# A change to a kernel

A Trainium2 kernel in raw Bass. Each change is traced through the code before it is run; then its result is given, and at the end why.

## The inputs

From the reference program:

~~~python
kernel_name = 'mk_recurrent_d1_jaxref_r8_0afde5'
~~~

The reference program's inputs, by name, type and shape:

~~~text
L0_attn_x: float32 [32, 256, 128]
L0_attn_ln1_w: float32 [128]
L0_attn_ln1_b: float32 [128]
L0_attn_ln2_w: float32 [128]
L0_attn_ln2_b: float32 [128]
L0_attn_time_decay: float32 [128]
L0_attn_time_first: float32 [128]
L0_attn_tmk: float32 [128]
L0_attn_tmv: float32 [128]
L0_attn_tmr: float32 [128]
L0_attn_att_kw: float32 [128, 128]
L0_attn_att_vw: float32 [128, 128]
L0_attn_att_rw: float32 [128, 128]
L0_attn_att_ow: float32 [128, 128]
L0_attn_f_tmk: float32 [128]
L0_attn_f_tmr: float32 [128]
L0_attn_f_kw: float32 [512, 128]
L0_attn_f_rw: float32 [128, 128]
L0_attn_f_vw: float32 [128, 512]
L0_ffn_gate_w: float32 [8, 128]
L0_ffn_shared_gate: float32 [256, 128]
L0_ffn_shared_up: float32 [256, 128]
L0_ffn_shared_down: float32 [128, 256]
L0_ffn_r_gate: float32 [8, 256, 128]
L0_ffn_r_up: float32 [8, 256, 128]
L0_ffn_r_down: float32 [8, 128, 256]
~~~

## The kernel

This version passes the check below. Parts that the changes do not touch are left out, as marked.

~~~python
import concourse.bass as bass
from concourse import mybir
from contextlib import ExitStack
BATCH, SEQ, CH = 32, 256, 128
TOKENS = BATCH * SEQ
P = 128
CHUNK = 512
BPC = CHUNK // SEQ
TPC = CHUNK // P
CHUNKS = TOKENS // CHUNK
TILES = TOKENS // P
FFN = 512
FQ = FFN // P
EXPERTS = 8
EF = 256
EQ = EF // P
GROUP = 4
GT = GROUP * TPC
XTILES = TILES + EXPERTS - 1
XROW = CH + 4
EXW = 2 * EF + EQ * CH
NOWHERE = 1 << 20
EPS = 1e-5
NEG = -1e38
NXS, NEW, NXH, NHX, AHEAD = 12, 5, 8, 3, 4
(V_G1, V_B1, V_G2, V_B2, V_DECAY, V_FIRST, V_TMK, V_TMV, V_TMR, V_FTMK, V_FTMR, V_W) = range(12)
NVEC = 11
K_ID, K_TRI, K_ONE, K_E8, K_CAP, K_TILE, K_TOK = 0, 128, 256, 384, 392, 456, 536
NCST = K_TOK + TILES
EARLY, LATE = 14, 16
E_STEP = 6
def plan():
    steps = [[[] for _ in range(8)] for _ in range(CHUNKS + 2)]
    shared = [("S", m, q) for m in range(EARLY) for q in range(2)] + [("D", EARLY - 1, 0)]
    for k in range(8):
        steps[0][k].append(shared.pop(0))
    for i in range(1, E_STEP):
        for k in (0, 2, 4, 6):
            steps[i][k].append(shared.pop(0))
    steps[E_STEP][0] += shared
    slots = [("E", n) for n in range(-2, XTILES + 2)]
    steps[E_STEP][0] += slots[:2]
    slots = slots[2:]
    width = 9
    for n, slot in enumerate(slots):
        place = n * 8 * width // len(slots)
        steps[E_STEP + place // 8][place % 8].append(slot)
    late = [("S", m, q) for m in range(EARLY, LATE) for q in range(2)] + [("D", LATE - 1, 0)]
    for k, item in zip((0, 1, 2, 3, 4), late):
        steps[CHUNKS][k].append(item)
    for c in range(6):
        steps[CHUNKS - 1][c + 2].append(("Z", c))
    for c in range(6, CHUNKS - 3):
        steps[CHUNKS][c - 6].append(("Z", c))
    for c in range(CHUNKS - 3, CHUNKS + 1):
        steps[CHUNKS + 1][0].append(("Z", c))
    return steps
PLAN = plan()
def program(nc, x, vecs, cst, att_w, f_kw, f_vw, gate_w, sh_up, sh_dn, ex_w, out):
    f32, i32 = mybir.dt.float32, mybir.dt.int32
    ALU, ACT, AX = mybir.AluOpType, mybir.ActivationFunctionType, mybir.AxisListType
    xs_dram = nc.dram_tensor("tokens_by_expert", [XTILES * P, XROW], f32, kind="Internal").ap()
    routed_dram = nc.dram_tensor("routed_out", [TOKENS, CH], f32, kind="Internal").ap()
    ctx = ExitStack()
    with ctx:
        def sb(name, width, dt=f32):
            return ctx.enter_context(nc.sbuf_tensor(name, [P, width], dt))
        def sem(name):
            return ctx.enter_context(nc.semaphore(name))
        def bank(name):
            return ctx.enter_context(nc.psum_tensor(name, [P, CHUNK], f32))
        XN = sb("xn", TILES * XROW)
        XT = sb("xt", TOKENS)
        VEC = sb("vectors", 12)
        CST = sb("consts", NCST)
        ATT = sb("att", 5 * CH)
        FKW = sb("fkw", FFN)
        FVW = sb("fvw", FQ * CH)
        GW = sb("gw", EXPERTS)
        SUP = sb("sup", 2 * EF)
        SDN = sb("sdn", EQ * CH)
        PAD = sb("pad_row", XROW)
        R2 = sb("r2", TILES)
        POS = sb("pos", TILES, i32)
        ET = sb("expert_of_tile", 80, i32)
        NH = sb("minus_half", TILES)
        XI = [sb(f"xi{u}", CHUNK) for u in range(4)]
        BS = [sb(f"bs{u}", TPC * 6) for u in range(2)]
        MV = sb("mv", TILES * 2)
        NM, VE, RS, NB, V2 = (sb(n, TILES) for n in ("nm", "ve", "rs", "nb", "v2"))
        MX, POSF = sb("mx", TILES), sb("posf", TILES)
        RT = sb("rt", 8 * EXPERTS)
        Z1, D1 = sb("z1", CHUNK), sb("d1", CHUNK)
        H1 = sb("h1", BPC * (SEQ + 1))
        XK, XV, XR = sb("xk", CHUNK), sb("xv", CHUNK), sb("xr", CHUNK)
        PP, E1, E2, EV = (sb(n, BPC * (SEQ + 1)) for n in ("pp", "e1", "e2", "ev"))
        BA = sb("bb_aa", 2 * BPC * (SEQ + 1))
        BB, AA = (BA[:, k * BPC * (SEQ + 1):(k + 1) * BPC * (SEQ + 1)] for k in range(2))
        DN, TV = sb("den_num", 2 * CHUNK), sb("tanh_d_and_value", 2 * CHUNK)
        (DEN, NUM), (TT, N2) = ((t[:, 0:CHUNK], t[:, CHUNK:2 * CHUNK]) for t in (DN, TV))
        DD, LQ = sb("dd", CHUNK), sb("lq", CHUNK)
        TR, RW = sb("tr", CHUNK), sb("rw", CHUNK)
        X2, Z2 = sb("x2", CHUNK), sb("z2", CHUNK)
# ... lines 104 to 106 left out
        TF, UU = sb("tf", CHUNK), D2
        RK = sb("rk", 2 * CHUNK)
        KK = sb("kk", FQ * CHUNK)
        CAND, OH, CUM = (KK[:, k * TILES * EXPERTS:(k + 1) * TILES * EXPERTS] for k in range(3))
        TG = [sb(f"tg{q}", CHUNK) for q in range(EQ)]
        HS = [sb(f"hs{u}", EQ * CHUNK) for u in range(2)]
        XS = [sb(f"xs{u}", XROW) for u in range(NXS)]
        EW = [sb(f"ew{u}", EXW) for u in range(NEW)]
        XH = [sb(f"xh{u}", P + CH) for u in range(NXH)]
        PX = [sb(f"px{u}", EF) for u in range(2)]
        HX = [sb(f"hx{u}", EF) for u in range(NHX)]
        RR = [EW[u][:, 0:CHUNK] for u in range(4)]
        BK, BV = bank("bank_k"), bank("bank_v")
        FA, FB = bank("bank_fa"), bank("bank_fb")
        FBA = (FB, FA)
        BO = bank("bank_out")
        RING = [bank(f"bank_ring{u}") for u in range(3)]
        GU, BX = RING[0:2], RING[2]
        s_w = sem("vectors_constants_router_loaded")
        s_wa = sem("attention_and_shared_weights_loaded")
        s_fill = sem("xs_dram_filled")
        s_pad = sem("pad_row_made")
# ... lines 129 to 135 left out
        s_xn, s_xnt, s_xt = sem("xn_made"), sem("xn_transposed"), sem("xt_made")
        s_v2, s_r2 = sem("xn_variance"), sem("r2")
        s_w0, s_w1 = sem("decay_exp"), sem("decay_negated")
        s_lg, s_rt, s_oh, s_rm = sem("logits"), sem("routing_chain"), sem("routing_side_chain"), sem("routing_prefix")
        s_sc = sem("scores_made")
        s_sct = [sem(f"rows_of_chunk{c}_scattered") for c in range(CHUNKS)]
        s_z1, s_z1t, s_h1, s_d1, s_mix = sem("z1"), sem("z1_transposed"), sem("h1"), sem("d1"), sem("mixed")
# ... lines 143 to 165 left out
        s_out = [sem(f"out_stored{u}") for u in range(4)]
        ident = CST[:, K_ID:K_ID + P]
        def vec(n):
            return VEC[:, n:n + 1]
        def tiles(ap):
            return ap.rearrange("p (j c) -> p j c", j=TPC)
        def batches(ap):
            return ap.rearrange("p (b t) -> p b t", b=BPC)
        def now(t):
            return t[:, :].rearrange("p (b t) -> p b t", b=BPC)[:, :, 1:SEQ + 1]
        def before(t):
            return t[:, :].rearrange("p (b t) -> p b t", b=BPC)[:, :, 0:SEQ]
        def per_tile(ap):
            return ap.unsqueeze(2).to_broadcast([P, TPC, CH])
        def part(t, c, w):
            return t[:, c * w:(c + 1) * w]
        rows_of_xn = XN[:, :].rearrange("p (n c) -> p n c", c=XROW)
        def xn(c):
            return rows_of_xn[:, c * TPC:(c + 1) * TPC, 0:CH]
        def xn_tile(t):
            return XN[:, t * XROW:t * XROW + CH]
        def stats(t, a, b):
            v = t[:, 2 * a:2 * b].rearrange("p (j s) -> p s j", s=2)
            return v[:, 0, :], v[:, 1, :]
        def rows(dram, c):
            return dram[c * CHUNK:(c + 1) * CHUNK, :].rearrange("(j p) c -> p j c", p=P)
        RT_CHOSEN = 4 * (CHUNKS // GROUP)
        RT_COUNTED = RT_CHOSEN + EXPERTS + 1
        RT_PLACED = RT_COUNTED + 12
        RT_DONE = RT_PLACED + 2
        def sent(n):
            return sum(1 for m in range(2, n) if m % NXH == n % NXH)
        def ring(k):
            return RING[k % 3]
# ... lines 200 to 205 left out
        def settle(eng):
            eng.sem_inc(s_settled, 1)
        @block.sync
        def _(sp):
            def load_x(c):
                if c >= 4:
                    sp.wait_ge(s_xn, c - 3)
                sp.dma_start(tiles(XI[c % 4][:, :]), rows(x, c)).then_inc(s_xi[c % 4], 16)
# ... lines 214 to 248 left out
            def load_final_routed(c):
                if c >= 4:
                    sp.wait_ge(s_fy, c - 3)
                sp.dma_start(tiles(RR[c % 4]), rows(routed_dram, c)).then_inc(s_fr_in[c % 4], 16)
            def store(c):
                sp.wait_ge(s_fo, c + 1)
                sp.dma_start(rows(out, c), xn(c)).then_inc(s_out[c % 4], 16)
# ... lines 256 to 272 left out
        def _(pe):
            def first_transpose(c):
                pe.wait_ge(s_xn, c + 1)
                if c >= 2:
                    pe.wait_ge(s_xt, c - 1)
                b = (BO, BV)[c % 2]
                for j in range(TPC):
                    last = nc.tensor.transpose(part(b, j, P), xn_tile(c * TPC + j), ident)
                last.then_inc(s_xnt, 1)
            def logits(c):
                pe.wait_ge(s_xt, c + 1)
                g = c // GROUP
                if c % GROUP == 0 and g > 1:
                    pe.wait_ge(s_rt, 4 * (g - 2) + 2)
                for j in range(TPC):
                    t = c * TPC + j
                    last = nc.tensor.matmul(part(FBA[g % 2], t % GT, EXPERTS), part(XT, t, P), GW[:, :],
                                            start=True, stop=True)
                last.then_inc(s_lg, 1)
            def routing_prefix():
                pe.wait_ge(s_rt, RT_COUNTED)
                nc.tensor.matmul(FB[:, 0:EXPERTS], CST[:, K_TRI:K_TRI + P], RT[:, 0:EXPERTS], start=True, stop=True)
                nc.tensor.matmul(FB[:, EXPERTS:2 * EXPERTS], CST[:, K_ONE:K_ONE + P], RT[:, 0:EXPERTS],
                                 start=True, stop=True).then_inc(s_rm, 1)
            def z1_transpose(c):
                pe.wait_ge(s_z1, c + 1)
                if c > 0:
                    pe.wait_ge(s_d, c)
                for j in range(TPC):
                    last = nc.tensor.transpose(part(BK, j, P), part(Z1, j, P), ident)
                last.then_inc(s_z1t, 1)
            def key_value(c):
                pe.wait_ge(s_mix, 3 * c + 1)
                nc.tensor.matmul(BK[:, :], part(ATT, 0, CH), XK[:, :], start=True, stop=True).then_inc(s_k, 1)
                pe.wait_ge(s_mix, 3 * c + 2)
                if c > 0:
                    pe.wait_ge(s_n2, c)
                else:
                    pe.wait_ge(s_xt, CHUNKS)
                nc.tensor.matmul(BV[:, :], part(ATT, 1, CH), XV[:, :], start=True, stop=True).then_inc(s_v, 1)
            def receptance(c):
                pe.wait_ge(s_mix, 3 * c + 3)
                if c > 1:
                    pe.wait_ge(s_rk, 4 * c - 5)
                elif c > 0:
                    pe.wait_ge(s_tr, c)
                else:
                    pe.wait_ge(s_rt, RT_CHOSEN - 2)
                nc.tensor.matmul(FA[:, :], part(ATT, 2, CH), XR[:, :], start=True, stop=True).then_inc(s_r, 1)
            def attention_out(c):
                pe.wait_ge(s_rw, c + 1)
                if c > 0:
                    pe.wait_ge(s_rk, 4 * c)
                else:
                    pe.wait_ge(s_rt, RT_DONE)
                for j in range(TPC):
                    last = nc.tensor.matmul(part(FB, j, CH), part(RW, j, P), part(ATT, 3, CH), start=True, stop=True)
                last.then_inc(s_att, 1)
# ... lines 331 to 340 left out
            def ffn_key(c, q):
# ... lines 342 to 344 left out
                elif q == 1:
                    pe.wait_ge(s_tf, c + 1)
                else:
                    pe.wait_ge(s_rk, 4 * c + q - 1)
                nc.tensor.matmul((FA, FB)[q % 2][:, :], part(FKW, q, P), XK2[:, :], start=True, stop=True)\
# ... lines 350 to 359 left out
            def shared_down(m):
# ... lines 361 to 366 left out
                last.then_inc(s_sd, 1)
            def shared_part(m, q):
                if q == 0:
                    if m == EARLY:
                        pe.wait_ge(s_hx, XTILES)
                        pe.wait_ge(s_xh, XTILES + 4)
                    if m > 1:
                        pe.wait_ge(s_sh, m - 1)
                    elif m == 0:
                        pe.wait_ge(s_xt, 1)
                else:
                    pe.wait_ge(s_tg, 2 * m + 1)
                nc.tensor.matmul(ring(5 * m + 3 * q)[:, :], part(SUP, q, P), part(XT, m, CHUNK), start=True, stop=True)\
                  .then_inc(s_sg, 1)
                if q == 1:
                    pe.wait_ge(s_hs, 2 * m + 1)
                elif m > 0:
                    pe.wait_ge(s_tg, 2 * m)
                nc.tensor.matmul(ring(5 * m + 3 * q + 1)[:, :], part(SUP, EQ + q, P), part(XT, m, CHUNK),
                                 start=True, stop=True).then_inc(s_su, 1)
                if q == 0 and m not in (0, EARLY):
                    shared_down(m - 1)
            def expert_slot(n):
                if n == -2:
                    pe.wait_ge(s_hs, 2 * EARLY)
                    pe.wait_ge(s_sh, EARLY)
                if 0 <= n < XTILES:
                    pe.wait_ge(s_xh, n + 1)
# ... lines 395 to 414 left out
                                                start=(q == 0), stop=(q == EQ - 1))
                    last.then_inc(s_dn, 1)
            def fill(i, k):
                for kind, n, q in [(item + (0,))[:3] for item in PLAN[i][k]]:
                    if kind == "S":
                        shared_part(n, q)
                    elif kind == "D":
                        shared_down(n)
                    elif kind == "E":
                        expert_slot(n)
            def step(i):
                C, P1 = 0 < i <= CHUNKS, i + 1 < CHUNKS
                if C:
                    attention_out(i - 1)
                if P1:
                    z1_transpose(i + 1)
                fill(i, 0)
                fill(i, 1)
                fill(i, 2)
                if i == 0:
                    routing_prefix()
                fill(i, 3)
                fill(i, 4)
                if C:
                    z2_transpose(i - 1)
                fill(i, 5)
                fill(i, 6)
                if C:
                    ffn_receptance(i - 1)
                fill(i, 7)
                if C:
                    ffn_key(i - 1, 0)
                    ffn_key(i - 1, 1)
                if P1:
                    key_value(i + 1)
                if C:
                    ffn_key(i - 1, 2)
                    ffn_key(i - 1, 3)
                if P1:
                    receptance(i + 1)
                if C:
                    ffn_value(i - 1)
            pe.wait_ge(s_w, 16 * 3)
            for c in range(CHUNKS):
                first_transpose(c)
                if c > 0:
                    logits(c - 1)
                if c == 9:
                    z1_transpose(0)
            logits(CHUNKS - 1)
            pe.wait_ge(s_wa, 16 * 5)
            pe.wait_ge(s_half, 1)
            key_value(0)
            receptance(0)
            for i in range(CHUNKS + 1):
                step(i)
        @block.scalar
        def _(act):
            for dst, src, s in ((VEC[:, 0:NVEC], vecs, s_w), (CST[:, :], cst, s_w), (GW[:, :], gate_w, s_w),
                                (ATT[:, :], att_w, s_wa), (SUP[:, :], sh_up, s_wa), (SDN[:, :], sh_dn, s_wa),
                                (FKW[:, :], f_kw, s_wa), (FVW[:, :], f_vw, s_wa)):
                act.dma_start(dst, src).then_inc(s, 16)
            def first_xn(c):
                act.wait_ge(s_nb, c + 1)
                for j in range(TPC):
                    t = c * TPC + j
                    last = nc.scalar.activation(xn_tile(t), part(XI[c % 4], j, P), ACT.Identity,
                                                bias=NB[:, t:t + 1], scale=RS[:, t:t + 1])
                last.then_inc(s_xn, 1)
            def first_xt(c):
                act.wait_ge(s_xnt, c + 1)
                nc.scalar.activation(part(XT, c, CHUNK), (BO, BV)[c % 2][:, :], ACT.Copy).then_inc(s_xt, 1)
            def second_rstd(a, b, n):
                act.wait_ge(s_v2, 3 * n + 3)
                nc.scalar.activation(R2[:, a:b], V2[:, a:b], ACT.Ln).then_inc(s_r2, 1)
                act.wait_ge(s_r2, 2 * n + 1)
                nc.scalar.activation(R2[:, a:b], R2[:, a:b], ACT.Exp, scale=-0.5).then_inc(s_r2, 1)
            def scores():
                act.wait_ge(s_rt, RT_CHOSEN - 3)
                act.wait_ge(s_tok, 1)
                nc.scalar.activation(rows_of_xn[:, :, CH + 1], MX[:, :], ACT.Sigmoid).then_inc(s_sc, 1)
            def make_h1(c):
                act.wait_ge(s_z1t, c + 1)
                if c > 0:
                    act.wait_ge(s_mix, 3 * c)
                nc.scalar.activation(now(H1), batches(BK[:, :]), ACT.Identity, bias=vec(V_B1), scale=vec(V_G1))\
                  .then_inc(s_h1, 1)
            def decays(c):
                act.wait_ge(s_b, c + 1)
                nc.scalar.activation(now(E2), now(E2), ACT.Exp).then_inc(s_e2, 1)
                act.wait_ge(s_a, c + 1)
                nc.scalar.activation(now(E1), now(E1), ACT.Exp).then_inc(s_e1, 1)
            def tanh_d(c):
                act.wait_ge(s_d, c + 1)
                if c > 0:
                    act.wait_ge(s_num, c)
                nc.scalar.activation(TT, DD[:, :], ACT.Tanh, scale=0.5).then_inc(s_tt, 1)
            def receptance(c):
                act.wait_ge(s_r, c + 1)
                if c > 0:
                    act.wait_ge(s_tn, c)
                nc.scalar.activation(TR[:, :], FA[:, :], ACT.Tanh, scale=0.5).then_inc(s_tr, 1)
            def inverse_of_den(c):
                act.wait_ge(s_num, c + 1)
                if c > 0:
                    act.wait_ge(s_rw, c)
                nc.scalar.activation(LQ[:, :], DEN, ACT.Ln, bias=CST[:, K_ONE:K_ONE + 1]).then_inc(s_lq, 1)
                act.wait_ge(s_lq, c + 1)
                nc.scalar.activation(LQ[:, :], LQ[:, :], ACT.Exp, scale=-1.0).then_inc(s_iq, 1)
            def make_z2(c):
                act.wait_ge(s_nb2, c + 1)
                if c > 0:
                    act.wait_ge(s_z2t, c)
                for j in range(TPC):
                    nc.scalar.activation(part(Z2, j, P), part(X2, j, P), ACT.Identity,
                                         bias=SM2[:, 2 * TPC + j:2 * TPC + j + 1],
                                         scale=SM2[:, TPC + j:TPC + j + 1]).then_inc(s_z2, 1)
            def make_h2(c):
                act.wait_ge(s_z2t, c + 1)
                if c > 0:
                    act.wait_ge(s_mix2, 2 * c)
                nc.scalar.activation(now(H2), batches(FB[:, :]), ACT.Identity, bias=vec(V_B2), scale=vec(V_G2))\
                  .then_inc(s_h2, 1)
            def ffn_tanh(c):
                act.wait_ge(s_fr, c + 1)
                if c > 0:
                    act.wait_ge(s_u, c)
                nc.scalar.activation(TF[:, :], FB[:, :], ACT.Tanh, scale=0.5).then_inc(s_tf, 1)
            def ffn_relu(c, q):
                act.wait_ge(s_fk, 4 * c + q + 1)
# ... lines 545 to 554 left out
            def shared_out(m):
                act.wait_ge(s_sd, m + 1)
                nc.scalar.activation(part(XT, m, CHUNK), ring(5 * (m + 1) + 2)[:, :], ACT.Copy).then_inc(s_sh, 1)
            def shared_part(m, q):
                act.wait_ge(s_sg, 2 * m + q + 1)
                if m > 0:
                    act.wait_ge(s_hs, 2 * m + q - 1)
                nc.scalar.activation(TG[q][:, :], ring(5 * m + 3 * q)[:, :], ACT.Silu).then_inc(s_tg, 1)
                if q == 0 and m not in (0, EARLY):
                    shared_out(m - 1)
            def scale_rows(n):
                act.wait_ge(s_xs[n % NXS], 16 * (n // NXS + 1))
                xs = XS[n % NXS]
                nc.scalar.activation(xs[:, 0:CH], xs[:, 0:CH], ACT.Identity, scale=xs[:, CH + 1:CH + 2])\
                  .then_inc(s_xsc, 1)
            def expert_slot(n):
                if n == -2:
                    for t in range(3):
                        scale_rows(t)
                a = 0 if n + 2 < XTILES else P
                b = P + CH if n >= 2 else P
                transposed(act, n + 2)
                if n >= 2:
                    act.wait_ge(s_gu, n - 1)
                if n >= 2 + NXH:
                    act.wait_ge(s_yo[n % NXH], 16 * sent(n))
                nc.scalar.activation(XH[n % NXH][:, a:b], BX[:, a:b], ACT.Copy).then_inc(s_xh, 1)
                if 0 <= n < XTILES:
                    act.wait_ge(s_gu, n + 1)
                    nc.scalar.activation(PX[n % 2][:, :], GU[n % 2][:, 0:EF], ACT.Silu).then_inc(s_px, 1)
                if 3 <= n + 4 < XTILES:
                    scale_rows(n + 4)
            def final_part(c):
                if c < CHUNKS:
                    act.wait_ge(s_fy, c + 1)
                    nc.scalar.activation(part(XT, c, CHUNK), part(XT, c, CHUNK), ACT.Silu).then_inc(s_fw, 1)
            def fill(i, k):
                for kind, n, q in [(item + (0,))[:3] for item in PLAN[i][k]]:
                    if kind == "S":
                        shared_part(n, q)
                    elif kind == "D":
                        shared_out(n)
                    elif kind == "E":
                        expert_slot(n)
                    elif kind == "Z":
                        final_part(n)
            def step(i):
                C, T, P1 = 0 < i <= CHUNKS, i < CHUNKS, i + 1 < CHUNKS
                fill(i, 0)
                if P1:
                    make_h1(i + 1)
                if T:
                    tanh_d(i)
                fill(i, 1)
                if C:
                    make_z2(i - 1)
                fill(i, 2)
                fill(i, 3)
                if T:
                    receptance(i)
                fill(i, 4)
                if C:
                    make_h2(i - 1)
                fill(i, 5)
                fill(i, 6)
                if C:
                    ffn_tanh(i - 1)
                fill(i, 7)
                if T:
                    nc.scalar.preload_act_table_set("natural_log_exp_and_others")
                if C:
                    ffn_relu(i - 1, 0)
                    ffn_relu(i - 1, 1)
                    ffn_square(i - 1, 0)
                if T:
                    inverse_of_den(i)
                if C:
                    ffn_relu(i - 1, 2)
                    ffn_relu(i - 1, 3)
                    ffn_square(i - 1, 2)
                if P1:
                    decays(i + 1)
                if T:
                    nc.scalar.preload_act_table_set("silu_and_others")
            nc.scalar.preload_act_table_set("natural_log_exp_and_others")
            act.wait_ge(s_w, 16 * 3)
            nc.scalar.activation(vec(V_W), vec(V_DECAY), ACT.Exp).then_inc(s_w0, 1)
            for c in range(CHUNKS):
                first_xn(c)
                if c > 0:
                    first_xt(c - 1)
                if c == 5:
                    second_rstd(0, GT, 0)
                    act.wait_ge(s_wa, 16 * 5)
                    nc.scalar.activation(part(ATT, 3, CH), part(ATT, 3, CH), ACT.Copy, scale=0.5).then_inc(s_half, 1)
                if c == 10:
                    act.wait_ge(s_init, 3)
                    make_h1(0)
            first_xt(CHUNKS - 1)
            second_rstd(GT, TILES, 1)
            decays(0)
            scores()
            nc.scalar.preload_act_table_set("silu_and_others")
            for i in range(CHUNKS + 2):
                step(i)
        @block.gpsimd
        def _(pool):
            nc.gpsimd.memset(PAD[:, :], 0.0).then_inc(s_pad, 1)
            pool.wait_ge(s_pad, 1)
            nc.gpsimd.memset(PAD[:, CH:CH + 1].bitcast(i32), NOWHERE).then_inc(s_pad, 1)
            nc.gpsimd.memset(NH[:, :], -0.5).then_inc(s_init, 1)
            nc.gpsimd.memset(PP[:, :], NEG).then_inc(s_init, 1)
            for t in (H1, H2, E1, E2, EV, BA):
                last = nc.gpsimd.memset(t[:, :], 0.0)
            last.then_inc(s_init, 1)
            nc.gpsimd.memset(rows_of_xn[:, :, CH:XROW], 0.0).then_inc(s_init, 1)
            pool.wait_ge(s_init, 4)
            def token_numbers():
                pool.wait_ge(s_w, 16 * 3)
                nc.gpsimd.tensor_copy(rows_of_xn[:, :, CH].bitcast(i32), CST[:, K_TOK:K_TOK + TILES]).then_inc(s_tok, 1)
            def first(c):
                a, b = c * TPC, (c + 1) * TPC
                mean, var = stats(MV, a, b)
                pool.wait_ge(s_mv, TPC * (c + 1))
                settle(pool)
                nc.gpsimd.tensor_scalar(VE[:, a:b], var, EPS, None, ALU.add).then_inc(s_ve, 1)
                nc.gpsimd.tensor_scalar(NM[:, a:b], mean, -1.0, None, ALU.mult).then_inc(s_nm, 1)
                pool.wait_ge(s_ve, c + 1)
                nc.gpsimd.tensor_tensor(RS[:, a:b], VE[:, a:b], NH[:, 0:TPC], ALU.pow).then_inc(s_rs, 1)
                pool.wait_ge(s_nm, c + 1)
                pool.wait_ge(s_rs, c + 1)
                nc.gpsimd.tensor_tensor(NB[:, a:b], NM[:, a:b], RS[:, a:b], ALU.mult).then_inc(s_nb, 1)
            def second_variance(a, b, n):
                mean, var = stats(MV, a, b)
                nc.gpsimd.tensor_tensor(V2[:, a:b], RS[:, a:b], var, ALU.mult).then_inc(s_v2, 1)
                pool.wait_ge(s_v2, 3 * n + 1)
                nc.gpsimd.tensor_tensor(V2[:, a:b], V2[:, a:b], RS[:, a:b], ALU.mult).then_inc(s_v2, 1)
                pool.wait_ge(s_v2, 3 * n + 2)
                nc.gpsimd.tensor_scalar(V2[:, a:b], V2[:, a:b], EPS, None, ALU.add).then_inc(s_v2, 1)
            def make_d1(c):
                pool.wait_ge(s_h1, c + 1)
                if c > 0:
                    pool.wait_ge(s_mix, 3 * c)
                nc.gpsimd.tensor_tensor(batches(D1[:, :]), now(H1), before(H1), ALU.subtract).then_inc(s_d1, 1)
            def rstd_of_x2(c):
                mean, var = stats(MV2, 0, TPC)
                pool.wait_ge(s_mv2, TPC * (c + 1))
                if c > 0:
                    pool.wait_ge(s_z2, TPC * c)
                settle(pool)
                nc.gpsimd.tensor_scalar(SM2[:, 0:TPC], var, EPS, None, ALU.add).then_inc(s_sm2, 1)
                nc.gpsimd.tensor_scalar(SM2[:, 2 * TPC:3 * TPC], mean, -1.0, None, ALU.mult).then_inc(s_nm2, 1)
                pool.wait_ge(s_sm2, c + 1)
                nc.gpsimd.tensor_tensor(SM2[:, TPC:2 * TPC], SM2[:, 0:TPC], NH[:, 0:TPC], ALU.pow).then_inc(s_rs2, 1)
                pool.wait_ge(s_nm2, c + 1)
                pool.wait_ge(s_rs2, c + 1)
                nc.gpsimd.tensor_tensor(SM2[:, 2 * TPC:3 * TPC], SM2[:, 2 * TPC:3 * TPC], SM2[:, TPC:2 * TPC],
                                        ALU.mult).then_inc(s_nb2, 1)
            def make_rw(c):
                pool.wait_ge(s_tn, c + 1)
                pool.wait_ge(s_iq, c + 1)
                if c > 0:
                    pool.wait_ge(s_att, c)
                nc.gpsimd.tensor_tensor(RW[:, :], NUM, LQ[:, :], ALU.mult).then_inc(s_rw, 1)
            def scatter_rows(t):
                settle(pool)
                nc.gpsimd.indirect_dma_start(
                    xs_dram, bass.IndirectOffsetOnAxis(ap=POS[:, t:t + 1], axis=0),
                    XN[:, t * XROW:(t + 1) * XROW], None).then_inc(s_sct[t // TPC], 16)
            def expert_slot(n):
                if n >= 2:
                    pool.wait_ge(s_xh, n + 3)
                    settle(pool)
                    nc.gpsimd.indirect_dma_start(
                        routed_dram, bass.IndirectOffsetOnAxis(ap=XS[(n - 2) % NXS][:, CH:CH + 1].bitcast(i32), axis=0),
                        XH[n % NXH][:, P:P + CH], None,
                        bounds_check=TOKENS - 1, oob_is_err=False).then_inc(s_yo[n % NXH], 16)
            def fill(i, k):
                for kind, n, q in [(item + (0,))[:3] for item in PLAN[i][k]]:
                    if kind == "E":
                        expert_slot(n)
            sending = iter(range(TILES))
            def scatter(count):
                for _, t in zip(range(count), sending):
                    scatter_rows(t)
            def step(i):
                C, T, P1 = 0 < i <= CHUNKS, i < CHUNKS, i + 1 < CHUNKS
                if C:
                    rstd_of_x2(i - 1)
                if P1:
                    make_d1(i + 1)
                for k in range(4):
                    fill(i, k)
                if 0 < i < E_STEP:
                    scatter(12)
                for k in range(4, 8):
                    fill(i, k)
                if i == 0:
                    pool.wait_ge(s_fill, 16)
                    pool.wait_ge(s_rt, RT_PLACED)
                    pool.wait_ge(s_sc, 1)
                    pool.wait_ge(s_tok, 1)
                    scatter(4)
                if T:
                    make_rw(i)
            token_numbers()
            for c in range(CHUNKS):
                first(c)
                if c == 3:
                    second_variance(0, GT, 0)
            second_variance(GT, TILES, 1)
            make_d1(0)
            for i in range(CHUNKS + 2):
                step(i)
        @block.vector
        def _(dve):
            def first_stats(c):
                dve.wait_ge(s_xi[c % 4], 16 * (c // 4 + 1))
                if c > 1:
                    dve.wait_ge(s_mv, TPC * (c - 1))
                for j in range(TPC):
                    nc.vector.bn_stats(part(BS[c % 2], j, 6), part(XI[c % 4], j, P)).then_inc(s_bn, 1)
            def first_aggregate(c):
                dve.wait_ge(s_bn, TPC * c + TPC)
                settle(dve)
                for j in range(TPC):
                    nc.vector.bn_aggr(part(MV, c * TPC + j, 2), part(BS[c % 2], j, 6)).then_inc(s_mv, 1)
            done = [0]
            def link(ins):
                done[0] += 1
                ins.then_inc(s_rt, 1)
                dve.wait_ge(s_rt, done[0])
            E, J = EXPERTS, TILES
# ... lines 788 to 792 left out
            def routing_choice(g):
                a, b = g * GT, (g + 1) * GT
                lg = part(FBA[g % 2], 0, GT * E).rearrange("p (j e) -> p j e", e=E)
                cand = part(CAND, g, GT * E).rearrange("p (j e) -> p j e", e=E)
                oh_je = OH[:, :].rearrange("p (e j) -> p j e", e=E)[:, a:b, :]
                dve.wait_ge(s_lg, GROUP * (g + 1))
                link(nc.vector.tensor_reduce(MX[:, a:b], lg, AX.X, ALU.max))
                link(nc.vector.tensor_tensor(cand, lg, MX[:, a:b].unsqueeze(2).to_broadcast([P, GT, E]), ALU.is_equal))
                link(nc.vector.tensor_tensor(cand, cand, CST[:, K_E8:K_E8 + E].unsqueeze(1).to_broadcast([P, GT, E]),
                                             ALU.mult))
                link(nc.vector.tensor_reduce(POSF[:, a:b], cand, AX.X, ALU.max))
                nc.vector.tensor_tensor(oh_je, cand, POSF[:, a:b].unsqueeze(2).to_broadcast([P, GT, E]), ALU.is_equal)\
                  .then_inc(s_oh, 1)
            def routing_counts():
                dve.wait_ge(s_oh, CHUNKS // GROUP)
                for e in range(E):
                    link(nc.vector.tensor_tensor_scan(cum[:, e, :], CST[:, K_ONE:K_ONE + J], oh[:, e, :], 0.0,
                                                      ALU.mult, ALU.add))
                link(nc.vector.tensor_copy(tot, cum[:, :, J - 1]))
            def routing_starts():
                dve.wait_ge(s_rm, 1)
                link(nc.vector.tensor_copy(before_me, FB[:, 0:E]))
                link(nc.vector.tensor_copy(counts, FB[:, E:2 * E]))
                link(nc.vector.tensor_tensor(cmp, counts.unsqueeze(2).to_broadcast([P, E, J]),
                                             CST[:, K_CAP:K_CAP + J].unsqueeze(1).to_broadcast([P, E, J]), ALU.is_gt))
                link(nc.vector.tensor_reduce(tiles_of, cmp, AX.X, ALU.add))
                link(nc.vector.tensor_tensor_scan(upto, CST[:, K_ONE:K_ONE + E], tiles_of, 0.0, ALU.mult, ALU.add))
                link(nc.vector.tensor_tensor(base, upto, tiles_of, ALU.subtract))
                link(nc.vector.tensor_scalar(base, base, float(P), -1.0, ALU.mult, ALU.add))
                link(nc.vector.tensor_tensor(base, base, before_me, ALU.add))
            def routing_rows():
                link(nc.vector.tensor_tensor(cum, cum, base.unsqueeze(2).to_broadcast([P, E, J]), ALU.add))
                link(nc.vector.tensor_tensor(cum, cum, oh, ALU.mult))
                link(nc.vector.tensor_reduce(POSF[:, :], CUM[:, :].rearrange("p (e j) -> p j e", e=E), AX.X, ALU.add))
                link(nc.vector.tensor_copy(POS[:, :], POSF[:, :]))
                X = 72
                last = CAND[0:1, 0:X * (E - 1)].rearrange("p (n e) -> p n e", e=E - 1)
                link(nc.vector.tensor_tensor(last, CST[0:1, K_TILE:K_TILE + X].unsqueeze(2).to_broadcast([1, X, E - 1]),
                                             upto[0:1, 0:E - 1].unsqueeze(1).to_broadcast([1, X, E - 1]), ALU.is_ge))
                nc.vector.tensor_reduce(CUM[0:1, 0:X], last, AX.X, ALU.add).then_inc(s_oh, 1)
                dve.wait_ge(s_oh, CHUNKS // GROUP + 1)
                link(nc.vector.tensor_copy(ET[0:1, 0:X], CUM[0:1, 0:X]))
            def make_z1(c):
                dve.wait_ge(s_r2, 2 if c < GROUP else 4)
                dve.wait_ge(s_xn, c + 1)
                if c > 0:
                    dve.wait_ge(s_z1t, c)
                nc.vector.tensor_tensor(tiles(Z1[:, :]), xn(c), per_tile(part(R2, c, TPC)), ALU.mult)\
                  .then_inc(s_z1, 1)
            def time_mixes(c):
                dve.wait_ge(s_d1, c + 1)
                if c > 0:
                    dve.wait_ge(s_r, c)
                for dst, m in ((XK, V_TMK), (XV, V_TMV), (XR, V_TMR)):
                    nc.vector.scalar_tensor_tensor(batches(dst[:, :]), batches(D1[:, :]), vec(m), before(H1),
                                                   ALU.mult, ALU.add).then_inc(s_mix, 1)
            def running_max(c):
                dve.wait_ge(s_k, c + 1)
                for b in range(BPC):
                    o = b * (SEQ + 1) + 1
                    nc.vector.tensor_tensor_scan(PP[:, o:o + SEQ], vec(V_W).to_broadcast([P, SEQ]),
                                                 part(BK, b, SEQ), NEG, ALU.add, ALU.max).then_inc(s_pp, 1)
            def differences(c):
                dve.wait_ge(s_pp, 2 * c + 2)
                if c > 0:
                    dve.wait_ge(s_aa, c)
                nc.vector.tensor_tensor(now(E2), batches(BK[:, :]), now(PP), ALU.subtract).then_inc(s_b, 1)
                nc.vector.scalar_tensor_tensor(now(E1), before(PP), vec(V_W), now(PP), ALU.add, ALU.subtract)\
                  .then_inc(s_a, 1)
                if c > 0:
                    dve.wait_ge(s_tt, c)
                nc.vector.scalar_tensor_tensor(batches(DD[:, :]), before(PP), vec(V_FIRST), batches(BK[:, :]),
                                               ALU.subtract, ALU.subtract).then_inc(s_d, 1)
            def wkv_b(c):
                dve.wait_ge(s_e2, c + 1)
                dve.wait_ge(s_v, c + 1)
                nc.vector.tensor_tensor(now(EV), now(E2), batches(BV[:, :]), ALU.mult).then_inc(s_ev, 1)
                dve.wait_ge(s_e1, c + 1)
                nc.vector.tensor_tensor_scan(BB, E1[:, :], E2[:, :], 0.0, ALU.mult, ALU.add).then_inc(s_bb, 1)
            def wkv_a(c):
                dve.wait_ge(s_ev, c + 1)
                nc.vector.tensor_tensor_scan(AA, E1[:, :], EV[:, :], 0.0, ALU.mult, ALU.add).then_inc(s_aa, 1)
                dve.wait_ge(s_tt, c + 1)
                nc.vector.scalar_tensor_tensor(N2, TT, 1.0, BV[:, :], ALU.subtract, ALU.mult).then_inc(s_n2, 1)
            def den_and_num(c):
                dve.wait_ge(s_bb, c + 1)
                dve.wait_ge(s_aa, c + 1)
                if c > 0:
                    dve.wait_ge(s_rw, c)
                dn = DN[:, :].rearrange("p (k b t) -> p k b t", k=2, b=BPC)
                ba = BA[:, :].rearrange("p (k b t) -> p k b t", k=2, b=BPC)[:, :, :, 0:SEQ]
                tt = batches(TT).unsqueeze(1).to_broadcast([P, 2, BPC, SEQ])
                nc.vector.scalar_tensor_tensor(dn, tt, 1.0, ba, ALU.add, ALU.mult).then_inc(s_w1b, 1)
                dve.wait_ge(s_w1b, c + 1)
                dve.wait_ge(s_n2, c + 1)
                nc.vector.tensor_tensor(DN[:, :], DN[:, :], TV[:, :], ALU.subtract).then_inc(s_num, 1)
# ... lines 889 to 893 left out
            def make_x2(c):
                dve.wait_ge(s_att, c + 1)
                if c > 0:
                    dve.wait_ge(s_s, c)
                    dve.wait_ge(s_z2, TPC * c)
                nc.vector.tensor_tensor(tiles(X2[:, :]), tiles(FB[:, :]), xn(c), ALU.add).then_inc(s_x2, 1)
                dve.wait_ge(s_x2, c + 1)
                for j in range(TPC):
                    nc.vector.bn_stats(part(BS2, j, 6), part(X2, j, P)).then_inc(s_bn2, 1)
                dve.wait_ge(s_bn2, TPC * c + TPC)
                settle(dve)
                for j in range(TPC):
                    nc.vector.bn_aggr(part(MV2, j, 2), part(BS2, j, 6)).then_inc(s_mv2, 1)
            def channel_mixes(c):
                dve.wait_ge(s_h2, c + 1)
                if c > 0:
                    dve.wait_ge(s_mix2, 2 * c)
                    dve.wait_ge(s_fk, 4 * c)
                nc.vector.tensor_tensor(batches(D2[:, :]), now(H2), before(H2), ALU.subtract).then_inc(s_d2, 1)
                dve.wait_ge(s_d2, c + 1)
                for dst, m in ((XR2, V_FTMR), (XK2, V_FTMK)):
                    nc.vector.scalar_tensor_tensor(batches(dst[:, :]), batches(D2[:, :]), vec(m), before(H2),
                                                   ALU.mult, ALU.add).then_inc(s_mix2, 1)
# ... lines 917 to 922 left out
            def make_s(c):
# ... lines 924 to 928 left out
                nc.vector.scalar_tensor_tensor(xn(c), tiles(UU[:, :]), 0.5, tiles(X2[:, :]), ALU.mult, ALU.add)\
                  .then_inc(s_s, 1)
            def shared_part(m, q):
                dve.wait_ge(s_tg, 2 * m + q + 1)
                dve.wait_ge(s_su, 2 * m + q + 1)
                if q == 0 and m > 1:
                    dve.wait_ge(s_sd, m - 1)
                nc.vector.tensor_tensor(part(HS[m % 2], q, CHUNK), TG[q][:, :], ring(5 * m + 3 * q + 1)[:, :], ALU.mult)\
                  .then_inc(s_hs, 1)
            def expert_slot(n):
                if 0 <= n < XTILES:
                    dve.wait_ge(s_px, n + 1)
                    if n >= NHX:
                        dve.wait_ge(s_dn, n - NHX + 1)
                    nc.vector.tensor_tensor(HX[n % NHX][:, :], PX[n % 2][:, :], GU[n % 2][:, EF:2 * EF], ALU.mult)\
                      .then_inc(s_hx, 1)
# ... lines 945 to 959 left out
            def fill(i, k):
                for kind, n, q in [(item + (0,))[:3] for item in PLAN[i][k]]:
                    if kind == "S":
                        shared_part(n, q)
                    elif kind == "E":
                        expert_slot(n)
                    elif kind == "Z":
                        final_part(n)
            def step(i):
                C, T, P1 = 0 < i <= CHUNKS, i < CHUNKS, i + 1 < CHUNKS
                if C:
                    make_x2(i - 1)
                fill(i, 0)
                if i == 0:
                    routing_counts()
                if T:
                    wkv_b(i)
                fill(i, 1)
                if T:
                    wkv_a(i)
                fill(i, 2)
                if i == 0:
                    routing_starts()
                if T:
                    den_and_num(i)
                fill(i, 3)
                if P1:
                    time_mixes(i + 1)
                if i == 0:
                    routing_rows()
                fill(i, 4)
                if C:
                    channel_mixes(i - 1)
                fill(i, 5)
                if T:
                    make_tn(i)
                fill(i, 6)
                if i + 2 < CHUNKS:
                    make_z1(i + 2)
                fill(i, 7)
                if C:
                    ffn_square(i - 1, 1)
                if P1:
                    running_max(i + 1)
                if C:
                    ffn_square(i - 1, 3)
                if P1:
                    differences(i + 1)
                if C:
                    make_s(i - 1)
            for c in range(CHUNKS):
                first_stats(c)
                if c > 0:
                    first_aggregate(c - 1)
                if c == 1:
                    dve.wait_ge(s_w, 16 * 3)
                    dve.wait_ge(s_w0, 1)
                    nc.vector.tensor_scalar(vec(V_W), vec(V_W), -1.0, None, ALU.mult).then_inc(s_w1, 1)
                    dve.wait_ge(s_w1, 1)
                    dve.wait_ge(s_init, 3)
                if c in (7, 11):
                    routing_choice((c - 7) // GROUP)
                if c == 9:
                    make_z1(0)
            first_aggregate(CHUNKS - 1)
            time_mixes(0)
            routing_choice(2)
            routing_choice(3)
            running_max(0)
            differences(0)
            make_z1(1)
            for i in range(CHUNKS + 2):
                step(i)
def constants():
    import numpy as np
    c = np.zeros((P, NCST), np.float32)
    p = np.arange(P)
    c[:, K_ID:K_ID + P] = np.eye(P)
    c[:, K_TRI:K_TRI + P] = p[:, None] < p[None, :]
    c[:, K_ONE:K_ONE + P] = 1.0
    c[:, K_E8:K_E8 + EXPERTS] = EXPERTS - np.arange(EXPERTS)
    c[:, K_CAP:K_CAP + TILES] = P * np.arange(TILES)
    c[:, K_TILE:K_TILE + 80] = np.arange(80)
    c[:, K_TOK:K_TOK + TILES] = P * np.arange(TILES)[None, :] + p[:, None]
    return c
def kernel(**inputs):
    import numpy as np
# ... lines 1047 to 1069 left out
    args = {k: nc.dram_tensor(k, v.shape, mybir.dt.from_np(v.dtype), kind="ExternalInput").ap()
            for k, v in arrays.items()}
    args["out"] = nc.dram_tensor("out", (TOKENS, CH), mybir.dt.float32, kind="ExternalOutput").ap()
    program(nc, **args)
    r = run_bass_kernel_spmd(nc, [arrays], core_ids=[0])
    return r.results[0]["out"].reshape(BATCH, SEQ, CH)
~~~

## The check

Each version is built for the chip and then run in the instruction-level simulator with its race detector on. The run must end, and the outputs must be finite and agree with the reference within bounds. A version can fail by a data race, a semaphore race, a deadlock, NaN or inf, wrong values, a read of memory that it has not written, or a refusal by the build. The simulator fills memory that was never written with NaN and refuses most reads of bytes that still belong to an earlier tile.

## Change 1, to the kernel above

~~~diff
--- before.py
+++ after.py
@@ -27,16 +27,19 @@
 NVEC = 11
 K_ID, K_TRI, K_ONE, K_E8, K_CAP, K_TILE, K_TOK = 0, 128, 256, 384, 392, 456, 536
 NCST = K_TOK + TILES
-EARLY, LATE = 14, 16
-E_STEP = 6
+EARLY = 16
+E_STEP = 5
+IN_FIRST = 14
 def plan():
+    first = [[] for _ in range(CHUNKS)]
     steps = [[[] for _ in range(8)] for _ in range(CHUNKS + 2)]
-    shared = [("S", m, q) for m in range(EARLY) for q in range(2)] + [("D", EARLY - 1, 0)]
-    for k in range(8):
-        steps[0][k].append(shared.pop(0))
-    for i in range(1, E_STEP):
+    shared = [("S", m, q) for m in range(CHUNKS) for q in range(2)] + [("D", CHUNKS - 1)]
+    for c in range(CHUNKS - IN_FIRST, CHUNKS):
+        first[c].append(shared.pop(0))
+    for i in range(E_STEP):
         for k in (0, 2, 4, 6):
-            steps[i][k].append(shared.pop(0))
+            if shared:
+                steps[i][k].append(shared.pop(0))
     steps[E_STEP][0] += shared
     slots = [("E", n) for n in range(-2, XTILES + 2)]
     steps[E_STEP][0] += slots[:2]
@@ -45,17 +48,12 @@
     for n, slot in enumerate(slots):
         place = n * 8 * width // len(slots)
         steps[E_STEP + place // 8][place % 8].append(slot)
-    late = [("S", m, q) for m in range(EARLY, LATE) for q in range(2)] + [("D", LATE - 1, 0)]
-    for k, item in zip((0, 1, 2, 3, 4), late):
-        steps[CHUNKS][k].append(item)
-    for c in range(6):
-        steps[CHUNKS - 1][c + 2].append(("Z", c))
-    for c in range(6, CHUNKS - 3):
-        steps[CHUNKS][c - 6].append(("Z", c))
+    for c in range(CHUNKS - 3):
+        steps[CHUNKS - 2 + (c + 3) // 8][(c + 3) % 8].append(("Z", c))
     for c in range(CHUNKS - 3, CHUNKS + 1):
         steps[CHUNKS + 1][0].append(("Z", c))
-    return steps
-PLAN = plan()
+    return first, steps
+FIRST, PLAN = plan()
 def program(nc, x, vecs, cst, att_w, f_kw, f_vw, gate_w, sh_up, sh_dn, ex_w, out):
     f32, i32 = mybir.dt.float32, mybir.dt.int32
     ALU, ACT, AX = mybir.AluOpType, mybir.ActivationFunctionType, mybir.AxisListType
@@ -88,7 +86,7 @@
         BS = [sb(f"bs{u}", TPC * 6) for u in range(2)]
         MV = sb("mv", TILES * 2)
         NM, VE, RS, NB, V2 = (sb(n, TILES) for n in ("nm", "ve", "rs", "nb", "v2"))
-        MX, POSF = sb("mx", TILES), sb("posf", TILES)
+        MX, POSF, SC = sb("mx", TILES), sb("posf", TILES), sb("sc", TILES)
         RT = sb("rt", 8 * EXPERTS)
         Z1, D1 = sb("z1", CHUNK), sb("d1", CHUNK)
         H1 = sb("h1", BPC * (SEQ + 1))
@@ -424,6 +422,8 @@
                         expert_slot(n)
             def step(i):
                 C, P1 = 0 < i <= CHUNKS, i + 1 < CHUNKS
+                if i == 0:
+                    routing_prefix()
                 if C:
                     attention_out(i - 1)
                 if P1:
@@ -431,8 +431,6 @@
                 fill(i, 0)
                 fill(i, 1)
                 fill(i, 2)
-                if i == 0:
-                    routing_prefix()
                 fill(i, 3)
                 fill(i, 4)
                 if C:
@@ -459,10 +457,13 @@
                 first_transpose(c)
                 if c > 0:
                     logits(c - 1)
+                if c == CHUNKS - IN_FIRST:
+                    pe.wait_ge(s_wa, 16 * 5)
+                for _, m, q in FIRST[c]:
+                    shared_part(m, q)
                 if c == 9:
                     z1_transpose(0)
             logits(CHUNKS - 1)
-            pe.wait_ge(s_wa, 16 * 5)
             pe.wait_ge(s_half, 1)
             key_value(0)
             receptance(0)
@@ -484,15 +485,19 @@
             def first_xt(c):
                 act.wait_ge(s_xnt, c + 1)
                 nc.scalar.activation(part(XT, c, CHUNK), (BO, BV)[c % 2][:, :], ACT.Copy).then_inc(s_xt, 1)
-            def second_rstd(a, b, n):
-                act.wait_ge(s_v2, 3 * n + 3)
+            def second_rstd(a, b):
+                act.wait_ge(s_v2, 6)
                 nc.scalar.activation(R2[:, a:b], V2[:, a:b], ACT.Ln).then_inc(s_r2, 1)
-                act.wait_ge(s_r2, 2 * n + 1)
+                act.wait_ge(s_r2, 2)
                 nc.scalar.activation(R2[:, a:b], R2[:, a:b], ACT.Exp, scale=-0.5).then_inc(s_r2, 1)
             def scores():
                 act.wait_ge(s_rt, RT_CHOSEN - 3)
                 act.wait_ge(s_tok, 1)
-                nc.scalar.activation(rows_of_xn[:, :, CH + 1], MX[:, :], ACT.Sigmoid).then_inc(s_sc, 1)
+                nc.scalar.activation(SC[:, :], MX[:, :], ACT.Exp, scale=-1.0).then_inc(s_sc, 1)
+                act.wait_ge(s_sc, 1)
+                nc.scalar.activation(SC[:, :], SC[:, :], ACT.Ln, bias=CST[:, K_ONE:K_ONE + 1]).then_inc(s_sc, 1)
+                act.wait_ge(s_sc, 2)
+                nc.scalar.activation(rows_of_xn[:, :, CH + 1], SC[:, :], ACT.Exp, scale=-1.0).then_inc(s_sc, 1)
             def make_h1(c):
                 act.wait_ge(s_z1t, c + 1)
                 if c > 0:
@@ -639,21 +644,24 @@
             nc.scalar.preload_act_table_set("natural_log_exp_and_others")
             act.wait_ge(s_w, 16 * 3)
             nc.scalar.activation(vec(V_W), vec(V_DECAY), ACT.Exp).then_inc(s_w0, 1)
+            nc.scalar.preload_act_table_set("silu_and_others")
             for c in range(CHUNKS):
                 first_xn(c)
                 if c > 0:
                     first_xt(c - 1)
+                for _, m, q in FIRST[c]:
+                    shared_part(m, q)
                 if c == 5:
-                    second_rstd(0, GT, 0)
                     act.wait_ge(s_wa, 16 * 5)
                     nc.scalar.activation(part(ATT, 3, CH), part(ATT, 3, CH), ACT.Copy, scale=0.5).then_inc(s_half, 1)
                 if c == 10:
                     act.wait_ge(s_init, 3)
                     make_h1(0)
             first_xt(CHUNKS - 1)
-            second_rstd(GT, TILES, 1)
+            nc.scalar.preload_act_table_set("natural_log_exp_and_others")
+            second_rstd(TPC, TILES)
+            scores()
             decays(0)
-            scores()
             nc.scalar.preload_act_table_set("silu_and_others")
             for i in range(CHUNKS + 2):
                 step(i)
@@ -691,6 +699,9 @@
                 nc.gpsimd.tensor_tensor(V2[:, a:b], V2[:, a:b], RS[:, a:b], ALU.mult).then_inc(s_v2, 1)
                 pool.wait_ge(s_v2, 3 * n + 2)
                 nc.gpsimd.tensor_scalar(V2[:, a:b], V2[:, a:b], EPS, None, ALU.add).then_inc(s_v2, 1)
+            def second_rstd(a, b):
+                pool.wait_ge(s_v2, 3)
+                nc.gpsimd.tensor_tensor(R2[:, a:b], V2[:, a:b], NH[:, a:b], ALU.pow).then_inc(s_r2, 1)
             def make_d1(c):
                 pool.wait_ge(s_h1, c + 1)
                 if c > 0:
@@ -746,13 +757,13 @@
                 for k in range(4):
                     fill(i, k)
                 if 0 < i < E_STEP:
-                    scatter(12)
+                    scatter(15)
                 for k in range(4, 8):
                     fill(i, k)
                 if i == 0:
                     pool.wait_ge(s_fill, 16)
                     pool.wait_ge(s_rt, RT_PLACED)
-                    pool.wait_ge(s_sc, 1)
+                    pool.wait_ge(s_sc, 3)
                     pool.wait_ge(s_tok, 1)
                     scatter(4)
                 if T:
@@ -761,8 +772,9 @@
             for c in range(CHUNKS):
                 first(c)
                 if c == 3:
-                    second_variance(0, GT, 0)
-            second_variance(GT, TILES, 1)
+                    second_variance(0, TPC, 0)
+                    second_rstd(0, TPC)
+            second_variance(TPC, TILES, 1)
             make_d1(0)
             for i in range(CHUNKS + 2):
                 step(i)
@@ -833,7 +845,7 @@
                 dve.wait_ge(s_oh, CHUNKS // GROUP + 1)
                 link(nc.vector.tensor_copy(ET[0:1, 0:X], CUM[0:1, 0:X]))
             def make_z1(c):
-                dve.wait_ge(s_r2, 2 if c < GROUP else 4)
+                dve.wait_ge(s_r2, 1 if c == 0 else 3)
                 dve.wait_ge(s_xn, c + 1)
                 if c > 0:
                     dve.wait_ge(s_z1t, c)
@@ -971,22 +983,20 @@
                     make_x2(i - 1)
                 fill(i, 0)
                 if i == 0:
-                    routing_counts()
+                    routing_starts()
                 if T:
                     wkv_b(i)
+                if i == 0:
+                    routing_rows()
                 fill(i, 1)
                 if T:
                     wkv_a(i)
                 fill(i, 2)
-                if i == 0:
-                    routing_starts()
                 if T:
                     den_and_num(i)
                 fill(i, 3)
                 if P1:
                     time_mixes(i + 1)
-                if i == 0:
-                    routing_rows()
                 fill(i, 4)
                 if C:
                     channel_mixes(i - 1)
@@ -1011,6 +1021,8 @@
                 first_stats(c)
                 if c > 0:
                     first_aggregate(c - 1)
+                for _, m, q in FIRST[c - 2] if c > 1 else ():
+                    shared_part(m, q)
                 if c == 1:
                     dve.wait_ge(s_w, 16 * 3)
                     dve.wait_ge(s_w0, 1)
@@ -1022,9 +1034,13 @@
                 if c == 9:
                     make_z1(0)
             first_aggregate(CHUNKS - 1)
+            for c in (CHUNKS - 2, CHUNKS - 1):
+                for _, m, q in FIRST[c]:
+                    shared_part(m, q)
             time_mixes(0)
             routing_choice(2)
             routing_choice(3)
+            routing_counts()
             running_max(0)
             differences(0)
             make_z1(1)
~~~

### Trace

1. Hunks, in diff order.
   - Constants and `plan()`: `EARLY=16`, `LATE` gone, `E_STEP=5`, new `IN_FIRST=14` and `FIRST`. S/D/E/Z items are placed anew.
   - New SBUF tensor `SC`, 64 fp32 columns.
   - PE: `routing_prefix` goes to the head of step 0. `shared_part` enters the first loop, and the `s_wa` wait moves to c=2.
   - ACT: `second_rstd` covers columns 4..63 with new `s_v2`/`s_r2` values. `scores` becomes Exp/Ln/Exp with three `s_sc` increments. Shared parts enter the first loop, table preloads change, and `scores` precedes `decays(0)`.
   - Pool: new `second_rstd` (pow, into `R2`, `s_r2`), variance split at TPC, `scatter(15)`, `s_sc` wait 3.
   - DVE: `make_z1` thresholds 1/3, routing blocks move earlier, shared parts lag by two chunks.

2. Plan counts. `shared` holds 32 S items and one D, 33 in all. `FIRST[2..15]` takes 14: (0,0)..(6,1). Steps 0..4 offer 20 places for 19 items: (7,0) at step 0 k0, (15,0) at step 4 k0, (15,1) at k2, D(15) at k4. `("D", 15)` gets its zero from `item + (0,)`. `XTILES = 71` gives 75 E slots; two sit at step 5 k0 and 73 spread by `n*72//73`, ending at step 13 k7. Z(0) is at step 14 k3, Z(12) at step 15 k7, Z(13..16) at step 17. Each item is placed once.

3. Is XT written before the early up-projections read it? At PE trip c, `logits(c - 1)` waits `s_xt >= c`, then (m,q) with c=2+2m+q reads chunk m. Trip 2 has c=2, m=0; trip 9 has m=3; trip 15 has m=6. Always m+1 <= c. SUP and SDN are covered by `pe.wait_ge(s_wa, 16 * 5)` at c=2, before the first shared matmul.

4. `shared_out(m)` overwrites XT chunk m. Could it overtake `logits(m)`? It waits `s_sd >= m+1`, from a PE matmul issued after `logits(m)` and after both parts of m. The Trainium skill says matmuls start and complete in program order, so those reads are over. Later chunks written by `first_xt` are disjoint columns.

5. Ring banks. Part m uses indices 5m, 5m+1, 5m+3, 5m+4, and the output is read from `ring(5 * (m + 1) + 2)`. Index 5m reuses 5m-3, the output of m-2, and `pe.wait_ge(s_sh, m - 1)` covers it. 5m+1 reuses 5m-2, covered by `s_tg 2m`; 5m+3 reuses 5m under `s_tg 2m+1`; 5m+4 reuses 5m+1 under `s_hs 2m+1`. For m=1, index 5 is bank 2, unused until then. The first phase's other banks are BO, BV, FA, FB and BK, all apart from RING. `shared_down`'s own waits are partly left out. TG reuse: ACT waits `s_hs 2m+q-1`, exactly the DVE read of (m-1,q).

6. Does the first loop lock up? PE trip c with q=1 needs `s_hs` from `FIRST[c-1]`, which DVE does at trip c+1. That trip first runs `first_stats(c+1)`, whose load needs `s_xn >= c-2`, already given, and `first_aggregate(c)`. c=3: DVE trip 4 does (0,0) after ACT trip 2. c=4: ACT's `shared_out(0)` needs PE's down, fed by DVE trip 5 doing (0,1), and trip 5 does not need ACT past trip 3. c=9: DVE's `make_z1(0)` waits only on `s_r2 1` and `s_xn 1`; PE then finishes (3,1) when DVE reaches trip 10 and issues `z1_transpose(0)`; ACT's `make_h1(0)` at trip 10 follows. `routing_choice(0)` at DVE trip 7 needs `logits(3)` from PE trip 4; `routing_choice(1)` at trip 11 needs PE trip 8. `logits(8)` and `logits(12)` need `s_rt` 2 and 6, produced at those two trips. c=15: (6,1) needs `s_hs 13`, from DVE's post-loop `FIRST[14]`, ahead of `time_mixes(0)`. No cycle appears.

7. `s_r2` now has two incrementing engines. Can `wait_ge(s_r2, 1)` in `make_z1(0)` be met by ACT's Ln in place of Pool's pow? ACT reaches that Ln only after its trip 10, where `make_h1(0)` waits `s_z1t 1`; that needs PE's wait on `s_z1 1`, which `make_z1(0)` itself increments. So Ln comes after the wait has passed, and only pow can meet it. ACT's `wait_ge(s_r2, 2)` needs both earlier increments, since its Exp comes later; 3 needs all three.

8. `R2` contents. Pool writes 0:4 after `s_v2 3`, as `V2 ** -0.5` with `NH` = -0.5 filled before `s_init 4`. ACT writes 4:64 after `s_v2 6`, and `second_variance(TPC, TILES, 1)` waits 4 and 5 internally, giving 6. RS for chunks 0..3 was awaited in `first(3)`. All of it is SBUF, which Pool may touch; pow on Pool is the operation `first` uses too.

9. Scores. `exp(-ln(1+exp(-x)))` is the sigmoid of x, with bias `CST[:, K_ONE]` = 1. MX is complete at `s_rt 13`, the max link of group 3. Each in-place step waits on its predecessor, and Pool waits 3 before scattering. Exp and Ln run under the set that the skill lists as holding both; the first-loop Silu runs under the silu set, with Identity/Copy filler in every set. Would `scores` before `decays(0)` block? It needs routing on DVE, which needs only PE's `logits(15)` and `time_mixes(0)`; neither needs `decays(0)`.

10. Routing order. The `link` count is 16 after the choices, 25 after `routing_counts`, 33 after starts, 37 at POS, 39 at ET: the constants still hold. `routing_prefix` writes FB after 25, past group 2's reads. PE issues `key_value(0)` before it, so `running_max(0)` after the counts is fed. DVE step 0's (7,0) needs PE's `z1_transpose(1)`, supplied by `differences(0)` and `make_z1(1)` before step 0. `attention_out(0)` still waits `RT_DONE` before writing FB, and the KK aliases are not overwritten before `ffn_key(0)`, which follows it.

11. Scatter: 4 + 4*15 = 64 tiles, finished in step 4, before E slots at step 5. Chunk c's tiles go out no later than before, and `make_s(c)` runs at step c+1; its wait lines are partly left out. `expert_slot(-2)` waits `s_hs 32` and `s_sh 16`, both supplied by step 4.

12. Z items: `make_s(12)` is in step 13 and Z(12) in step 15; `make_s(15)` is in step 16 and Z(15) in step 17. E ends in step 13 before Z(0) at step 14, and Pool's last sends do not need DVE's step 14. `final_part`, `load_final_x` and the SP order are partly left out, so their counts are unread. Space: printed tensors plus about 8 KiB for left-out ones come to near 202 KiB of 208; `SC` adds 256 bytes.

13. Weighing. No fault was met in the printed lines. The riskiest new access is the mixed-writer `R2` under `s_r2`, closed by `act.wait_ge(s_z1t, c + 1)` in `make_h1(0)`, which puts Ln after the wait for 1. Residual risk lies in the left-out final and load lines. The forecast is that the version will pass.

Verdict before the run: it passes the check (chance of passing: 84 in 100).

### Result

The version passed the check.

## Why change 1 passed

A near version deadlocked:

~~~text
DeadlockException: Deadlock detected!
simulate(): machine quiescent with 17 timeline(s) still parked — deadlock:
  core 0 I-1554: parked on SemWait { wait: SyncWait { sync_type: semaphore, id: 118, ant_name: Some("xn_made"), wait_mode: sem_ge_imm, wait_value: Some(3), wait_reg: None }, receive_overhead_ns: 12 }
  core 0 I-3900: parked on SemWait { wait: SyncWait { sync_type: semaphore, id: 117, ant_name: Some("x_minus_mean_rstd"), wait_mode: sem_ge_imm, wait_value: Some(3), wait_reg: None }, receive_overhead_ns: 8 }
[cut]
~~~

From that version to this one:

~~~diff
--- before.py
+++ after.py
@@ -1022,5 +1022,5 @@
                 if c > 0:
                     first_aggregate(c - 1)
-                for _, m, q in FIRST[c]:
+                for _, m, q in FIRST[c - 2] if c > 1 else ():
                     shared_part(m, q)
                 if c == 1:
@@ -1035,4 +1035,7 @@
                     make_z1(0)
             first_aggregate(CHUNKS - 1)
+            for c in (CHUNKS - 2, CHUNKS - 1):
+                for _, m, q in FIRST[c]:
+                    shared_part(m, q)
             time_mixes(0)
             routing_choice(2)
~~~

The fragile spot is where the DVE's shared parts sit in the first loop. The DVE also runs `first_aggregate`, which feeds everything the ACT needs to start a chunk.

The near version ran `FIRST[c]` at DVE trip c. At trip 2 only `first_aggregate(1)` has run, and `shared_part(0, 0)` waits `s_tg` >= 1. ACT makes that Silu after `first_xn(2)`, which waits `s_nb` >= 3. Pool gives the third `s_nb` only after `first(2)` sees `s_mv` >= 12, and that comes from `first_aggregate(2)`, at DVE trip 3. The cycle closes. The message shows `xn_made` parked at 3, which fits PE's `first_transpose(2)` (SP's `load_x(6)` waits for the same value), and `x_minus_mean_rstd` at 3, which is likely `s_nb` in `first_xn(2)` (its declaration is left out). The DVE and Pool waits are cut from the message; their part is read from the printed code.

`FIRST[c - 2] if c > 1 else ()` moves (0,0) to trip 4, after `first_aggregate(3)`. The loop after `first_aggregate(CHUNKS - 1)` issues the two left over, (6,0) and (6,1), which PE's `wait_ge(s_hs, 13)` in (6,1) and the later parts need.

The rule, from the code: each engine runs its queue in program order, so a wait must not stand before an instruction on its own queue that its increment depends on.

On a chip. No chip run of this version is shown, and a pass in the simulator leaves that open.

The trace in hindsight. Step 6 decided it: it ran the two-trip lag and noted `first_aggregate(c)` already issued at DVE trip c+1, so ACT is never starved.

Step 9 is false: routing "needs only PE's logits(15) and `time_mixes(0)`". The DVE first issues `shared_part` for (6,0) and (6,1), waiting `s_tg` 13 and 14 and `s_su` 13 and 14. ACT's share comes from its first loop, ahead of `scores`, so the conclusion stands.

Step 13 named `R2` as riskiest; the lag was riskier, though step 6 had closed it.

Steps 5, 11 and 12 leaned on left-out lines (`shared_down`, `make_s`, `final_part`, loads); the space total in step 12 included a guess. The pass settles the left-out waits and counts for the simulator only.

To carry over. When work that waits on other engines is woven into a producer loop, check for each engine that its wait does not precede, on its own queue, the instruction that the awaited increment depends on, and count the lag from the first trip.
